# A change to a kernel

A Trainium2 kernel in Tile for eight cores. Each change is traced through the code before it is run; then its result is given, and at the end why.

## The inputs

From the reference program:

~~~python
kernel_name = 'mk_sandwich_d1_jaxref_r4_3895c6'
_drawn_inputs = setup_float32
def setup_float32(seed: int=0):
    np.random.seed(seed)
    _w = jnp.asarray
    def _L0_attn_setup():
        import jax, jax.numpy as jnp
        import numpy as np
        import math
        B, S, D = (4, 512, 256)
        H = 16
        HD = D // H
        DL = 64
        LAMBDA_DECAY = 0.01
        key = jax.random.key(0)
        ks = jax.random.split(key, 8)
        sc = lambda fan_in: 1.0 / math.sqrt(fan_in)
        return {'x': jax.random.normal(ks[0], (B, S, D), dtype=jnp.float32), 'W_q': jax.random.normal(ks[1], (D, D), dtype=jnp.float32) * sc(D), 'W_k': jax.random.normal(ks[2], (D, D), dtype=jnp.float32) * sc(D), 'W_v': jax.random.normal(ks[3], (D, D), dtype=jnp.float32) * sc(D), 'W_o': jax.random.normal(ks[4], (D, D), dtype=jnp.float32) * sc(D), 'W_down_kv': jax.random.normal(ks[5], (D, DL), dtype=jnp.float32) * sc(D), 'W_up_k': jax.random.normal(ks[6], (DL, D), dtype=jnp.float32) * sc(DL), 'W_up_v': jax.random.normal(ks[7], (DL, D), dtype=jnp.float32) * sc(DL)}
    _L0_attn_in = _L0_attn_setup()
    def _L0_ffn_setup():
        import jax, jax.numpy as jnp
        import numpy as np
        HIDDEN = 256
        N_ROUTED = 16
        N_SHARED = 2
        TOP_K = 2
        MID_R = HIDDEN // 4
        MID_S = HIDDEN // 2
        key = jax.random.key(0)
        ks = jax.random.split(key, 8)
        s = 0.02
        return {'x': jax.random.normal(ks[0], (2, 256, HIDDEN), dtype=jnp.float32), 'router_w': jax.random.normal(ks[1], (HIDDEN, N_ROUTED), dtype=jnp.float32) * s, 'wg_r': jax.random.normal(ks[2], (N_ROUTED, HIDDEN, MID_R), dtype=jnp.float32) * s, 'wu_r': jax.random.normal(ks[3], (N_ROUTED, HIDDEN, MID_R), dtype=jnp.float32) * s, 'wd_r': jax.random.normal(ks[4], (N_ROUTED, MID_R, HIDDEN), dtype=jnp.float32) * s, 'wg_s': jax.random.normal(ks[5], (N_SHARED, HIDDEN, MID_S), dtype=jnp.float32) * s, 'wu_s': jax.random.normal(ks[6], (N_SHARED, HIDDEN, MID_S), dtype=jnp.float32) * s, 'wd_s': jax.random.normal(ks[7], (N_SHARED, MID_S, HIDDEN), dtype=jnp.float32) * s}
    _L0_ffn_in = _L0_ffn_setup()
    _d = {'L0_attn_x': _L0_attn_in['x'], 'L0_attn_W_q': _L0_attn_in['W_q'], 'L0_attn_W_k': _L0_attn_in['W_k'], 'L0_attn_W_v': _L0_attn_in['W_v'], 'L0_attn_W_o': _L0_attn_in['W_o'], 'L0_attn_W_down_kv': _L0_attn_in['W_down_kv'], 'L0_attn_W_up_k': _L0_attn_in['W_up_k'], 'L0_attn_W_up_v': _L0_attn_in['W_up_v'], 'L0_ffn_router_w': _L0_ffn_in['router_w'], 'L0_ffn_wg_r': _L0_ffn_in['wg_r'], 'L0_ffn_wu_r': _L0_ffn_in['wu_r'], 'L0_ffn_wd_r': _L0_ffn_in['wd_r'], 'L0_ffn_wg_s': _L0_ffn_in['wg_s'], 'L0_ffn_wu_s': _L0_ffn_in['wu_s'], 'L0_ffn_wd_s': _L0_ffn_in['wd_s']}
    _x0 = _d['L0_attn_x']
    _d['L0_attn_x'] = jax.random.normal(jax.random.fold_in(jax.random.key(0), 1), (2, 2048, 256), dtype=_x0.dtype)
    del _x0
    return _d
def setup_float32(seed=0):
    import zlib
    import numpy as np
    out = dict(_drawn_inputs(seed))
    spreads = {}
    factors = {}
    for name, (base, spread) in spreads.items():
        noise = np.random.default_rng([zlib.crc32(name.encode()), seed]).standard_normal(out[name].shape)
        drawn = base * np.exp(spread * noise) if base else spread * noise
        out[name] = jnp.asarray(drawn.astype(out[name].dtype))
    for name, factor in factors.items():
        out[name] = (out[name] * factor).astype(out[name].dtype)
    return out
def setup_inputs():
    return {k: jnp.asarray(v).astype(jnp.bfloat16) for k, v in setup_float32(0).items()}
~~~

## The kernel

This version passes the check below.

~~~python
import math
from contextlib import ExitStack
import ml_dtypes
import numpy as np
import concourse.bass as bass
from concourse import mybir
F32 = mybir.dt.float32
BF = mybir.dt.bfloat16
I32 = mybir.dt.int32
I16 = mybir.dt.int16
U32 = mybir.dt.uint32
ALU = mybir.AluOpType
ACTF = mybir.ActivationFunctionType
AX = mybir.AxisListType
LAM = 0.01
EPS = 1e-5
LIMIT = 70.0
def input_shard_spec():
    return {"L0_attn_x": ("core_a", None, None)}
def _tables():
    t = np.zeros((4, 128, 12), np.float32)
    lq = math.log(1.0 / 16.0)
    for c in range(4):
        for p in range(128):
            before = p % 32 < 16
            row = [-LAM, lq] if before else [LAM, -LAM * 511 + lq]
            row += [LAM, -LAM * 511] if before else [-LAM, 0.0]
            row += [math.exp(LAM * 511) if before else 0.0, 0.0 if before else math.exp(LAM * 511)]
            for r in (1, 2, 3):
                if c + r < 4:
                    row.append(0.0 if before else math.exp(-LAM * (512 * r - 511)))
                else:
                    row.append(math.exp(-LAM * (512 * (4 - r) - 511)) if before else 0.0)
            t[c, p, : len(row)] = row
    return t
def kernel(tc, ins, outs):
    nc = tc.nc
    np_bf = ml_dtypes.bfloat16
    x = ins["L0_attn_x"]
    out = outs[0]
    tab_d = nc.inline_tensor(_tables(), name="facs")
    ident_d = nc.inline_tensor(np.eye(128).astype(np_bf), name="ident_bf")
    identf_d = nc.inline_tensor(np.eye(128).astype(np.float32), name="ident_f32")
    jj, ii = np.meshgrid(np.arange(128), np.arange(128), indexing="ij")
    dm_d = nc.inline_tensor(np.exp(-2 * LAM * np.maximum(jj - ii, 0)).astype(np.float32), name="dmat")
    blk = np.kron(np.eye(8), np.ones((16, 16))).astype(np.float32)
    blk_d = nc.inline_tensor(blk, name="blockmask")
    with ExitStack() as es:
        wp = es.enter_context(tc.sbuf_pool(name="wp", bufs=1))
        sb = es.enter_context(tc.sbuf_pool(name="sb", bufs=2))
        pp = es.enter_context(tc.sbuf_pool(name="pp", bufs=5))
        work = [0.0]
        def mm(o, lhsT, rhs, **kw):
            k, m = lhsT.shape[0], lhsT.free_size() if hasattr(lhsT, "free_size") else int(np.prod(lhsT.shape[1:]))
            work[0] += int(np.prod(o.shape[1:])) * k / 128 * m / 128
            nc.tensor.matmul(o, lhsT=lhsT, rhs=rhs, **kw)
        def tr(o, i, idt):
            work[0] += int(np.prod(o.shape[1:])) * i.shape[0] / 128
            nc.tensor.transpose(o, i, idt)
        def W(shape, dt, name):
            return wp.tile(shape, dt, name=name)
        xs = [W([128, 4, 256], BF, f"x{r}") for r in range(4)]
        pid = nc.sync.partition_id()
        def load_x(r):
            nc.sync.dma_start(
                out=xs[r][:],
                in_=x[0, bass.ds(((pid + r) % 4) * 512, 512), :].rearrange("(a p) d -> p a d", p=128),
            )
        wk = W([128, 2, 256], BF, "wk")
        wv = W([128, 2, 256], BF, "wv")
        wq = W([128, 2, 256], BF, "wq")
        wd = W([128, 2, 64], BF, "wd")
        wuk = W([64, 256], BF, "wuk")
        wuv = W([64, 256], BF, "wuv")
        ident = W([128, 128], BF, "ident")
        identf = W([128, 128], F32, "identf")
        tab = W([128, 12], F32, "tab")
        dm = W([128, 1, 128], F32, "dm")
        load_x(0)
        nc.scalar.dma_start(out=wk[:], in_=ins["L0_attn_W_k"][:, :].rearrange("(k p) d -> p k d", p=128))
        nc.scalar.dma_start(out=wv[:], in_=ins["L0_attn_W_v"][:, :].rearrange("(k p) d -> p k d", p=128))
        nc.scalar.dma_start(out=ident[:], in_=ident_d[:, :])
        nc.sync.dma_start(
            out=tab[:], in_=tab_d[bass.ds(pid % 4, 1), :, :].rearrange("a p f -> p (a f)")
        )
        nc.scalar.dma_start(out=wd[:], in_=ins["L0_attn_W_down_kv"][:, :].rearrange("(k p) d -> p k d", p=128))
        nc.scalar.dma_start(out=wq[:], in_=ins["L0_attn_W_q"][:, :].rearrange("(k p) d -> p k d", p=128))
        nc.sync.dma_start(out=wuk[:], in_=ins["L0_attn_W_up_k"][:, :])
        nc.sync.dma_start(out=wuv[:], in_=ins["L0_attn_W_up_v"][:, :])
        load_x(1)
        nc.sync.dma_start(out=dm[:, 0, :], in_=dm_d[:, :])
        load_x(2)
        load_x(3)
        wo = W([128, 2, 256], BF, "wo")
        rw = W([128, 2, 16], BF, "rw")
        wg = W([128, 2, 1280], BF, "wg")
        wu = W([128, 2, 1280], BF, "wu")
        wdn = W([128, 10, 256], BF, "wdn")
        nc.sync.dma_start(out=identf[:], in_=identf_d[:, :])
        nc.sync.dma_start(out=wo[:], in_=ins["L0_attn_W_o"][:, :].rearrange("(k p) n -> p k n", p=128))
        nc.sync.dma_start(out=rw[:], in_=ins["L0_ffn_router_w"][:, :].rearrange("(k p) e -> p k e", p=128))
        for dst, r_, s_ in ((wg, "L0_ffn_wg_r", "L0_ffn_wg_s"), (wu, "L0_ffn_wu_r", "L0_ffn_wu_s")):
            for k in range(2):
                nc.sync.dma_start(
                    out=dst[:, k, 0:1024].rearrange("p (e m) -> p e m", m=64),
                    in_=ins[r_][:, k * 128 : (k + 1) * 128, :].rearrange("e p m -> p e m"),
                )
                nc.sync.dma_start(
                    out=dst[:, k, 1024:1280].rearrange("p (e m) -> p e m", m=128),
                    in_=ins[s_][:, k * 128 : (k + 1) * 128, :].rearrange("e p m -> p e m"),
                )
        nc.sync.dma_start(
            out=wdn[:, 0:8, :],
            in_=ins["L0_ffn_wd_r"][:, :, :].rearrange("e m d -> (e m) d").rearrange("(t p) d -> p t d", p=128),
        )
        nc.sync.dma_start(out=wdn[:, 8:10, :], in_=ins["L0_ffn_wd_s"][:, :, :].rearrange("n p d -> p n d"))
        blk = W([128, 128], F32, "blk")
        nc.sync.dma_start(out=blk[:], in_=blk_d[:, :])
        es.enter_context(
            tc.manual_schedule(
                engines={
                    mybir.EngineType.PE,
                    mybir.EngineType.Activation,
                    mybir.EngineType.DVE,
                    mybir.EngineType.Pool,
                }
            )
        )
        zero = W([128, 128], BF, "zero")
        nc.gpsimd.memset(zero[:], 0.0)
        mhalf = W([128, 4], F32, "mhalf")
        nc.vector.memset(mhalf[:], -0.5)
        warm = W([128, 4], F32, "warm")
        io512 = W([128, 512], F32, "io512")
        nc.gpsimd.iota(io512[:], pattern=[[1, 512]], base=0, channel_multiplier=0, allow_small_or_imprecise_dtypes=True)
        io16 = io512[:, 0:16]
        facq = W([128, 512], F32, "facq")
        fack = W([128, 512], F32, "fack")
        vs = W([128, 16, 16, 32], BF, "vs")
        qs = W([128, 4, 512], BF, "qs")
        kp = W([128, 4, 512], BF, "kp")
        km = W([128, 4, 512], BF, "km")
        ko = W([128, 4, 3, 512], BF, "ko")
        def banks(pool):
            def get(dt=F32):
                return pool.tile([128, 512 if dt == F32 else 1024], dt, name="w", tag="w")[:]
            return get
        def dup(ap):
            p = ap.shape[0]
            n = ap.shape[1] // 16
            return ap.rearrange("p (h d) -> p h d", d=16).unsqueeze(2).to_broadcast([p, n, 2, 16])
        def stats(blocks, name):
            n = len(blocks)
            st = sb.tile([128, n, 6], F32, name=name + "st", tag=f"st{n}", bufs=4)
            mv = sb.tile([128, n, 2], F32, name=name + "mv", tag=f"mv{n}", bufs=8)
            for i in range(n):
                nc.vector.bn_stats(st[:, i, :], blocks[i])
            for i in range(n):
                nc.vector.bn_aggr(mv[:, i, :], st[:, i, :])
            ve = sb.tile([128, n], F32, name=name + "ve", tag=f"ve{n}", bufs=4)
            nc.vector.tensor_scalar(ve[:], mv[:, :, 1], EPS, None, op0=ALU.add)
            rs = sb.tile([128, n], F32, name=name + "rs", tag=f"rs{n}", bufs=8)
            nc.gpsimd.tensor_tensor(rs[:], ve[:], mhalf[:, 0:n], op=ALU.pow)
            return mv, rs
        xns = [W([128, 4, 256], BF, f"xn{r}") for r in range(4)]
        xnT = [W([128, 2, 512], BF, f"xnT{r}") for r in range(4)]
        xst = {}
        def x_stats(r, half):
            xst[r, half] = stats([xs[r][:, 2 * half + i, :] for i in range(2)], "x")
        st4 = W([128, 4, 6], F32, "st4")
        def x_stats4(r, half):
            for i in range(2):
                nc.vector.bn_stats(st4[:, 2 * half + i, :], xs[r][:, 2 * half + i, :])
            if half:
                mv = W([128, 4, 2], F32, f"mv4{r}")
                rs = W([128, 4], F32, f"rs4{r}")
                for i in range(4):
                    nc.vector.bn_aggr(mv[:, i, :], st4[:, i, :])
                nc.vector.tensor_scalar(rs[:], mv[:, :, 1], EPS, None, op0=ALU.add)
                nc.gpsimd.tensor_tensor(rs[:], rs[:], mhalf[:], op=ALU.pow)
                for h in range(2):
                    xst[r, h] = mv[:, 2 * h : 2 * h + 2, :], rs[:, 2 * h : 2 * h + 2]
        def x_norm(r, a, eng):
            mv, rs = xst[r, a // 2]
            i = a % 2
            eng.tensor_scalar(
                xns[r][:, a, :], xs[r][:, a, :], mv[:, i, 0:1], rs[:, i : i + 1], op0=ALU.subtract, op1=ALU.mult
            )
        def x_norm_act(r, a):
            mv, rs = xst[r, a // 2]
            i = a % 2
            nb = sb.tile([128, 1], F32, name="xnb", tag="xnb", bufs=4)
            nc.gpsimd.tensor_scalar(nb[:], mv[:, i, 0:1], rs[:, i : i + 1], -1.0, op0=ALU.mult, op1=ALU.mult)
            nc.scalar.activation(
                xns[r][:, a, :], xs[r][:, a, :], ACTF.Identity, bias=nb[:, 0:1], scale=rs[:, i : i + 1]
            )
        def x_trans(r, half, bk, copy):
            p = bk(BF)
            for k in range(2):
                for i in range(2):
                    a = 2 * half + i
                    tr(
                        p[:, k * 256 + i * 128 : k * 256 + i * 128 + 128], xns[r][:, a, k * 128 : (k + 1) * 128], ident[:]
                    )
            copy(
                xnT[r][:, :, half * 256 : half * 256 + 256],
                p[:, 0:512].rearrange("p (k n) -> p k n", k=2),
            )
        def prep_x(r, bk):
            p = bk(BF)
            for k in range(2):
                for a in range(4):
                    tr(p[:, k * 512 + a * 128 : k * 512 + a * 128 + 128], xns[r][:, a, k * 128 : (k + 1) * 128], ident[:])
            yield
            nc.vector.tensor_copy(xnT[r][:].rearrange("p k n -> p (k n)"), p)
        wck = W([128, 2, 512], BF, "wck")
        wcv = W([128, 2, 256], BF, "wcv")
        wqd = W([128, 2, 512], BF, "wqd")
        def proj(p, w, r, g, c0, c1):
            for k in range(2):
                mm(
                    p[:, 0 : c1 - c0],
                    lhsT=w[:, k, g * 128 : (g + 1) * 128],
                    rhs=xnT[r][:, k, c0:c1],
                    start=k == 0,
                    stop=k == 1,
                )
        def k_out(dst, p, c0, c1, col):
            nc.vector.scalar_tensor_tensor(
                dst, p, tab[:, col : col + 1], fack[:, c0:c1], op0=ALU.mult, op1=ALU.mult
            )
        def prep_k0(g, bk):
            p = bk()
            proj(p, wck, 0, g, 0, 512)
            yield
            k_out(kp[:, g, 0:256], p[:, 0:256], 0, 256, 4)
            k_out(km[:, g, 128:512], p[:, 128:512], 128, 512, 5)
        def prep_k0_rest(g, bk):
            p = bk()
            proj(p, wck, 0, g, 256, 512)
            yield
            k_out(kp[:, g, 256:512], p[:, 0:256], 256, 512, 4)
        def prep_k(r, g, bk):
            p = bk()
            proj(p, wck, r, g, 0, 512)
            yield
            k_out(ko[:, g, r - 1, :], p, 0, 512, 5 + r)
        def prep_q(g0, half, bk):
            p = bk()
            c = slice(half * 256, half * 256 + 256)
            for g in range(2):
                proj(p[:, g * 256 : (g + 1) * 256], wqd, 0, g0 + g, c.start, c.stop)
            yield
            nc.vector.tensor_tensor(
                qs[:, g0 : g0 + 2, c],
                p.rearrange("p (g n) -> p g n", g=2),
                facq[:, c].unsqueeze(1).to_broadcast([128, 2, 256]),
                op=ALU.mult,
            )
        def prep_v(r, half, bk, copy):
            p = bk()
            for a in range(4):
                for k in range(2):
                    mm(
                        p[:, a * 128 : (a + 1) * 128],
                        lhsT=xnT[r][:, k, a * 128 : (a + 1) * 128],
                        rhs=wcv[:, k, half * 128 : half * 128 + 128],
                        start=k == 0,
                        stop=k == 1,
                    )
            yield
            copy(
                vs[:, 4 * r : 4 * r + 4, 8 * half : 8 * half + 8, 0:16],
                p.rearrange("p (a h d) -> p a h d", a=4, d=16),
            )
        units = [
            [(a, g) for g in (0, 1) for a in (0, 1)],
            [(a, g) for g in (2, 3) for a in (0, 1)],
            [(2, g) for g in range(4)],
            [(3, g) for g in range(4)],
        ]
        order = []
        for u, pairs in enumerate(units):
            if u < 2:
                order += [(a, g, r, h) for r in range(4) for a, g in pairs for h in range(4)]
            else:
                order += [(a, g, r, h) for a, g in pairs for r in range(4) for h in range(4)]
        slot = {ag: (u, i) for u, pairs in enumerate(units) for i, ag in enumerate(pairs)}
        tiles = []
        while order:
            n = 3 - len(tiles) % 2
            tiles.append(order[:n])
            order = order[n:]
        accs = {}
        def qk(ps, t, ti):
            n = 3 - ti % 2
            s = ps.tile([128, n, 512], F32, name="s", tag=f"s{n}")
            pt = pp.tile([128, n, 512], BF, name="p", tag=f"p{n}")
            for kk in range(4):
                for i, (a, g, r, h) in enumerate(t):
                    rows = slice(32 * h, 32 * h + 32)
                    cols = slice(kk * 128, kk * 128 + 128)
                    if r == 0:
                        kt = (kp if kk <= a else km)[rows, g, cols]
                    else:
                        kt = ko[rows, g, r - 1, cols]
                    mm(
                        s[:, i, cols], lhsT=kt, rhs=qs[rows, g, a * 128 : (a + 1) * 128], start=True, stop=True
                    )
            own = [i for i, (a, g, r, h) in enumerate(t) if r == 0]
            while own:
                n = sum(1 for i in own if t[i][0] == t[own[0]][0])
                a, i = t[own[0]][0], own[0]
                v = s[:, i : i + n, a * 128 : (a + 1) * 128]
                nc.vector.tensor_tensor(v, v, dm[:].to_broadcast([128, n, 128]), op=ALU.mult)
                own = own[n:]
            return pt, lambda: nc.scalar.activation(pt[:, 0 : len(t), :], s[:, 0 : len(t), :], ACTF.Exp)
        ready = {}
        def keep_warm(acc):
            for h in range(4):
                mm(
                    acc[32 * h : 32 * h + 32, :],
                    lhsT=zero[:, 0:32],
                    rhs=wck[:, 0, :],
                    start=False,
                    stop=False,
                    skip_group_check=True,
                )
        credit = [0.0]
        boost = {4: 2, 5: 2, 28: 2, 30: 2, 52: 2, 54: 2} | {i: 1 for i in range(68, 101, 4)} | {i: 1 for i in range(79, 92, 2)} | {79: 2, 81: 2}
        def pace(ti):
            credit[0] = min(credit[0] + work[0] - 1300, 500)
            work[0] = 0
            if accs and not flushed[0]:
                n = boost.get(ti, 0)
                while n > 0 or credit[0] < -256:
                    keep_warm(accs[max(accs)])
                    credit[0] += work[0]
                    work[0] = 0
                    n -= 1
            elif accs and max(accs) < 2:
                p = mbank()
                for _ in range(3):
                    mm(p, lhsT=zero[:], rhs=wck[:, 0, :], start=True, stop=True, skip_group_check=True)
            flushed[0] = False
        ready = {}
        left = {u: 16 for u in range(4)}
        flushed = [False]
        def open_acc(u):
            accs[u] = ps.tile([128, 512], F32, name="acc", tag="acc")
            mm(accs[u][:], lhsT=zero[:], rhs=wck[:, 0, :], start=True, stop=False, skip_group_check=True)
        def pv(t, pt):
            for i, b in enumerate(t):
                a, g, r, h = b
                ready.setdefault((a, g, r), {})[h] = pt[:, i, :]
                if len(ready[a, g, r]) < 4:
                    continue
                u, c = slot[a, g]
                if u not in accs:
                    open_acc(u)
                for kk in range(4):
                    for hh, p in ready[a, g, r].items():
                        mm(
                            accs[u][32 * hh : 32 * hh + 32, c * 128 : (c + 1) * 128],
                            lhsT=vs[:, 4 * r + kk, 4 * g + hh, :],
                            rhs=p[:, kk * 128 : (kk + 1) * 128],
                            start=False,
                            stop=(r, kk) == (3, 3),
                            skip_group_check=True,
                        )
                del ready[a, g, r]
                left[u] -= 1
                if u == 3 and r == 3:
                    yield u, [(a, g)]
                elif left[u] == 0:
                    flushed[0] = True
                    yield u, units[u]
        osb = [W([128, 256], BF, f"o_{a}") for a in range(4)]
        oexact = W([128, 4, 256], BF, "oexact")
        unsafe = W([128, 1], I32, "unsafe")
        def merge(a, c0, c1):
            nc.vector.copy_predicated(
                osb[a][:, c0:c1], unsafe[:].to_broadcast([128, c1 - c0]), oexact[:, a, c0:c1]
            )
        wckc = W([128, 2, 256], BF, "wckc")
        safe = W([128, 2], F32, "safe")
        ones = W([128, 128], F32, "ones")
        def bound(hf, bk):
            gram = sb.tile([128, 2, 128], BF, name="gram", tag="gram")
            z = sb.tile([128, 1], F32, name="z", tag="z")
            p = bk()
            for j, w in enumerate((wq, wckc)):
                for k in range(2):
                    c = w[:, k, hf * 128 : (hf + 1) * 128]
                    mm(p[:, j * 128 : (j + 1) * 128], lhsT=c, rhs=c, start=k == 0, stop=k == 1)
            nc.vector.tensor_tensor(
                gram[:],
                p[:, 0:256].rearrange("p (j n) -> p j n", j=2),
                blk[:].unsqueeze(1).to_broadcast([128, 2, 128]),
                op=ALU.mult,
            )
            yield
            p = bk()
            for j in range(2):
                mm(p[:, j * 128 : (j + 1) * 128], lhsT=gram[:, j, :], rhs=gram[:, 1 - j, :], start=True, stop=True)
            t = sb.tile([128, 2, 128], F32, name="gg", tag="gg")
            nc.vector.tensor_copy(t[:, 0, :], p[:, 0:128])
            nc.vector.scalar_tensor_tensor(
                t[:, 1, :], t[:, 0, :], 1.0, p[:, 128:256], op0=ALU.mult, op1=ALU.mult, accum_out=z[:]
            )
            yield
            p = bk()
            mm(p[:, 0:1], lhsT=blk[:], rhs=z[:], start=True, stop=True)
            nc.vector.tensor_scalar(safe[:, hf : hf + 1], p[:, 0:1], (LIMIT / 16) ** 4, None, op0=ALU.is_le)
            del p
            yield
        def verdict(bk):
            p = bk()
            mm(p[:, 0:2], lhsT=ones[:], rhs=safe[:], start=True, stop=True)
            cnt = W([128, 1], F32, "cnt")
            nc.vector.reduce_sum(cnt[:], p[:, 0:2], axis=AX.X)
            nc.vector.tensor_scalar(unsafe[:], cnt[:], 255.5, None, op0=ALU.is_lt)
        def exact(ps):
            after = W([128, 4, 512], I16, "every_2")
            dmT = W([128, 128], F32, "dmT")
            p = ps.tile([128, 512], F32, name="m0", tag="m0")
            nc.tensor.transpose(p[:, 0:128], dm[:, 0, :], identf[:])
            nc.vector.tensor_copy(dmT[:], p[:, 0:128])
            nc.vector.memset(km[:, :, 0:128], 0.0)
            for a in range(4):
                nc.vector.tensor_scalar(after[:, a, :], io512[:], 128.0 * a + 127.5, None, op0=ALU.is_gt)
            hmask = W([128, 4], F32, "hmask")
            for h in range(4):
                nc.vector.reduce_max(hmask[:, h : h + 1], identf[:, 32 * h : 32 * h + 32], axis=AX.X)
            P = W([128, 2048], BF, "every_0")
            PT = W([128, 16, 128], BF, "every_1")
            mx = W([128, 4], F32, "mxex")
            def head(a, g, h):
                q = sb.tile([128, 128], BF, name="qex", tag="qex")
                nc.vector.tensor_scalar(
                    q[:],
                    qs[:, bass.ds(g, 1), bass.ds(a * 128, 128)].rearrange("p o n -> p (o n)"),
                    hmask[:, bass.ds(h, 1)],
                    None,
                    op0=ALU.mult,
                )
                s3 = ps.tile([128, 3, 512], F32, name="s", tag="s3")
                s2 = ps.tile([128, 2, 512], F32, name="s", tag="s2")
                for i, w in enumerate((kp, km)):
                    kt = w[:, bass.ds(g, 1), :].rearrange("p o n -> p (o n)")
                    nc.tensor.matmul(s2[:, i, :], lhsT=q[:], rhs=kt, start=True, stop=True)
                for r in range(3):
                    kt = ko[:, bass.ds(g, 1), r, :].rearrange("p o n -> p (o n)")
                    nc.tensor.matmul(s3[:, r, :], lhsT=q[:], rhs=kt, start=True, stop=True)
                own = s2[:, 0, :]
                nc.vector.copy_predicated(
                    own, after[:, bass.ds(a, 1), :].rearrange("p o n -> p (o n)"), s2[:, 1, :]
                )
                diag = s2[:, 0, bass.ds(a * 128, 128)]
                nc.vector.tensor_tensor(diag, diag, dmT[:], op=ALU.mult)
                nc.vector.reduce_max(mx[:, 0:1], own, axis=AX.X)
                nc.vector.reduce_max(mx[:, 1:2], s3[:].rearrange("p r n -> p (r n)"), axis=AX.X)
                nc.vector.tensor_scalar(mx[:, 0:1], mx[:, 0:1], mx[:, 1:2], -1.0, op0=ALU.max, op1=ALU.mult)
                nc.scalar.activation(P[:, 0:512], own, ACTF.Exp, bias=mx[:, 0:1])
                nc.scalar.activation(P[:, 512:2048], s3[:].rearrange("p r n -> p (r n)"), ACTF.Exp, bias=mx[:, 0:1])
                for i in range(2):
                    p = ps.tile([128, 1024], BF, name=f"m{i}", tag=f"m{i}")
                    for j in range(8):
                        b = 8 * i + j
                        nc.tensor.transpose(p[:, j * 128 : (j + 1) * 128], P[:, b * 128 : (b + 1) * 128], ident[:])
                    nc.vector.tensor_copy(PT[:, 8 * i : 8 * i + 8, :].rearrange("p j n -> p (j n)"), p[:])
                o = s2[:, 1, 0:32]
                for b in range(16):
                    v = vs[:, b, bass.ds(g * 4 + h, 1), :].rearrange("p o d -> p (o d)")
                    nc.tensor.matmul(o, lhsT=PT[:, b, :], rhs=v, start=b == 0, stop=b == 15)
                nc.vector.reciprocal(mx[:, 2:3], o[:, 16:17])
                nc.vector.tensor_scalar(
                    oexact[:, bass.ds(a, 1), bass.ds(g * 64 + h * 16, 16)].rearrange("p o d -> p (o d)"),
                    o[:, 0:16],
                    mx[:, 2:3],
                    None,
                    op0=ALU.mult,
                )
            with tc.For_i(0, 4) as a:
                with tc.For_i(0, 4) as g:
                    with tc.For_i(0, 4) as h:
                        head(a, g, h)
        def norm(u, pairs, bk):
            c0, n = slot[pairs[0]][1], len(pairs)
            t = sb.tile([128, 512], F32, name="u", tag="u", bufs=5)
            nc.vector.tensor_copy(t[:, 0 : n * 128], accs[u][:, c0 * 128 : (c0 + n) * 128])
            yield "p"
            p = bk()
            for i in range(n):
                tr(p[:, i * 128 : (i + 1) * 128], t[:, i * 128 : (i + 1) * 128], identf[:])
            yield "v"
            v = p[:, 0 : n * 128].rearrange("p (h d) -> p h d", d=32)
            rc = sb.tile([128, 16], F32, name="rc", tag="rc")
            nc.vector.reciprocal(rc[:, 0 : 4 * n], v[:, :, 16])
            by = {}
            for i, (a, g) in enumerate(pairs):
                by.setdefault(a, []).append((i, g))
            for a, l in by.items():
                st = l[1][0] - l[0][0] if len(l) > 1 else 1
                m = len(l)
                i0, g0 = l[0]
                vv = p[:, 0:512].rearrange("p (c h d) -> p c h d", h=4, d=32)[:, i0 : i0 + st * (m - 1) + 1 : st, :, 0:16]
                rr = rc[:].rearrange("p (c h) -> p c h", h=4)[:, i0 : i0 + st * (m - 1) + 1 : st, :]
                nc.vector.tensor_tensor(
                    osb[a][:, g0 * 64 : (g0 + m) * 64].rearrange("p (c h d) -> p c h d", h=4, d=16),
                    vv,
                    rr.unsqueeze(3).to_broadcast([128, m, 4, 16]),
                    op=ALU.mult,
                )
                if u:
                    merge(a, 0 if u == 1 else g0 * 64, (g0 + m) * 64)
        xnb, x2Ts, mvs1 = {}, {}, {}
        late = []
        def front(blocks, bk):
            def T(a, shape, dt, name):
                return W(shape, dt, f"{name}_{a}")
            n = len(blocks)
            def turn_(srcs):
                p = bk(BF)
                for i, src in enumerate(srcs):
                    for k in range(2):
                        c = i * 256 + k * 128
                        tr(p[:, c : c + 128], src[:, k * 128 : (k + 1) * 128], ident[:])
                return p
            yield "p"
            p = turn_([osb[a] for a in blocks])
            yield "v"
            oT = sb.tile([128, 2, 256], BF, name="oT", tag="oT")
            nc.vector.tensor_copy(oT[:, 0:n, :].rearrange("p a n -> p (a n)"), p[:, 0 : n * 256])
            del p
            yield "p"
            yb = bk()
            ys = [yb[:, i * 256 : (i + 1) * 256] for i in range(n)]
            for i in range(n):
                for k in range(2):
                    mm(ys[i], lhsT=oT[:, i, k * 128 : (k + 1) * 128], rhs=wo[:, k, :], start=k == 0, stop=k == 1)
            yield "v"
            m1 = [stats([y], "y") for y in ys]
            yield "v"
            zs = []
            for a, y, (mv1, rs1) in zip(blocks, ys, m1):
                x1s = T(a, [128, 256], F32, "x1s")
                nc.vector.scalar_tensor_tensor(x1s[:], y, rs1[:, 0:1], xs[0][:, a, :], op0=ALU.mult, op1=ALU.add)
                zs.append(stats([x1s[:]], "z"))
                xnb[a] = x1s
            del ys, y, yb
            yield "v"
            if n > 1:
                yield "v"
                yield "v"
            x2s = []
            for a, (mv, rs), (mv1, rs1) in zip(blocks, zs, m1):
                x2 = T(a, [128, 256], BF, "x2")
                nc.vector.tensor_scalar(x2[:], xnb[a][:], mv[:, 0, 0:1], rs[:, 0:1], op0=ALU.subtract, op1=ALU.mult)
                x2s.append(x2)
                mvs1[a] = T(a, [128, 1], F32, "m1")
                nc.vector.tensor_tensor(mvs1[a][:], mv1[:, 0, 0:1], rs1[:, 0:1], op=ALU.mult)
            yield "p"
            p = turn_(x2s)
            yield "v"
            x2T = sb.tile([128, 4, 128], BF, name="x2T", tag="x2T")
            nc.vector.tensor_copy(x2T[:, 0 : 2 * n, :].rearrange("p a n -> p (a n)"), p[:, 0 : n * 256])
            for i, a in enumerate(blocks):
                x2Ts[a] = x2T[:, 2 * i : 2 * i + 2, :]
            del p
        everys = {}
        fins = []
        def collect(a):
            everys[a] = W([128, 8, 256], BF, f"every_{a}")
            return tc.collective(replica_groups=[list(range(8))], shared_outs=[everys[a][:]], sems=1)
        def send(cc, a, fin):
            (recv,) = cc.sems
            cc.remote_dma_broadcast_einops(everys[a][:], fin[:], remote_sem=recv, repeat="R p f -> S p R f")
            cc.wait_inc(recv, 16, acquire=[everys[a][:]])
        def store(a):
            o = out[:, :, :].rearrange("z s d -> (z s) d").rearrange("(r a p) d -> p r a d", r=8, p=128)
            nc.sync.dma_start(out=o[:, :, a, :], in_=everys[a][:])
        def ffn(a, bk):
            def T(shape, dt, name):
                return W(shape, dt, f"{name}_{a}")
            def mid(p, c, w, m, cnt):
                for i in range(cnt):
                    for k in range(2):
                        mm(
                            p[:, c + i * 128 : c + (i + 1) * 128],
                            lhsT=w[:, k, (m + i) * 128 : (m + i + 1) * 128],
                            rhs=x2Ts[a][:, k, :],
                            start=k == 0,
                            stop=k == 1,
                        )
                return p[:, c : c + cnt * 128]
            def gate(p, m, cnt):
                gp = mid(p, 0, wg, m, cnt)
                th = sb.tile([128, 512], F32, name="th", tag="th")
                nc.scalar.activation(th[:, 0 : cnt * 128], gp, ACTF.Tanh, scale=0.5)
                return gp, th
            def silu2(gp, th):
                w = gp.shape[1]
                t1 = sb.tile([128, 512], BF, name="t1", tag="t1")
                nc.vector.scalar_tensor_tensor(t1[:, 0:w], th[:, 0:w], 1.0, gp, op0=ALU.add, op1=ALU.mult)
                return t1
            hT = T([128, 10, 128], BF, "hT")
            def hv(m, cnt):
                return hT[:, m : m + cnt, :].rearrange("p a n -> p (a n)")
            comb = T([128, 16], BF, "comb")
            def topk():
                top = T([128, 8], F32, "top")
                idx = T([128, 8], U32, "idx")
                sm = T([128, 1], F32, "sm")
                den = T([128, 1], F32, "den")
                idf = T([128, 2], F32, "idf")
                wt = T([128, 2], F32, "wt")
                cb = T([128, 2, 16], F32, "cb")
                nc.vector.max_with_indices(top[:], idx[:], e[:])
                nc.vector.reduce_sum(sm[:], e[:], axis=AX.X)
                nc.vector.reduce_sum(den[:], top[:, 0:2], axis=AX.X)
                nc.vector.tensor_copy(idf[:], idx[:, 0:2])
                nc.vector.scalar_tensor_tensor(den[:], sm[:], 1e-9, den[:], op0=ALU.mult, op1=ALU.add)
                nc.vector.reciprocal(den[:], den[:])
                nc.gpsimd.tensor_scalar(wt[:], top[:, 0:2], den[:, 0:1], 0.5, op0=ALU.mult, op1=ALU.mult)
                for j in range(2):
                    nc.gpsimd.tensor_scalar(
                        cb[:, j, :], io16, idf[:, j : j + 1], wt[:, j : j + 1], op0=ALU.is_equal, op1=ALU.mult
                    )
                nc.gpsimd.tensor_tensor(comb[:], cb[:, 0, :], cb[:, 1, :], op=ALU.add)
            yield "pp"
            x1s = xnb[a]
            g8 = gate(bk(), 8, 2)
            p = bk()
            lp = p[:, 256:272]
            for k in range(2):
                mm(lp, lhsT=x2Ts[a][:, k, :], rhs=rw[:, k, :], start=k == 0, stop=k == 1)
            u8 = mid(p, 0, wu, 8, 2)
            yield "v"
            mx = T([128, 1], F32, "mx")
            nc.vector.reduce_max(mx[:], lp, axis=AX.X)
            e = T([128, 16], F32, "e")
            nc.vector.tensor_scalar(e[:], lp, mx[:, 0:1], None, op0=ALU.subtract)
            nc.scalar.activation(e[:], e[:], ACTF.Exp)
            t1 = silu2(*g8)
            nc.vector.scalar_tensor_tensor(hv(8, 2), t1[:, 0:256], 0.5, u8, op0=ALU.mult, op1=ALU.mult)
            del p, lp, g8, u8
            yield "pp"
            g0 = gate(bk(), 0, 4)
            u0 = mid(bk(), 0, wu, 0, 4)
            yield "w"
            if a == 3:
                topk()
            t1 = silu2(*g0)
            t20 = sb.tile([128, 512], BF, name="t20", tag="t20")
            nc.vector.tensor_tensor(t20[:], t1[:], u0, op=ALU.mult)
            del g0, u0
            if a < 3:
                topk()
            yield "pp"
            g4 = gate(bk(), 4, 4)
            u4 = mid(bk(), 0, wu, 4, 4)
            yield "w"
            t1 = silu2(*g4)
            t24 = sb.tile([128, 512], BF, name="t24", tag="t24")
            nc.vector.tensor_tensor(t24[:], t1[:], u4, op=ALU.mult)
            del g4, u4
            yield "pp"
            def spread(m):
                cp = bk()
                for i in range(4):
                    for j in range(2):
                        e_ = 2 * (m + i) + j
                        mm(
                            cp[64 * j : 64 * j + 64, i * 128 : (i + 1) * 128],
                            lhsT=comb[:, e_ : e_ + 1].to_broadcast([128, 64]),
                            rhs=ident[:],
                            start=True,
                            stop=True,
                            skip_group_check=True,
                        )
                return cp
            c0, c4 = spread(0), spread(4)
            yield "w"
            nc.vector.tensor_tensor(hv(0, 4), t20[:], c0, op=ALU.mult)
            nc.vector.tensor_tensor(hv(4, 4), t24[:], c4, op=ALU.mult)
            del c0, c4
            yield "p"
            y = bk()[:, 0:256]
            for j, m in enumerate((8, 9, 0, 1, 2, 3, 4, 5, 6, 7)):
                mm(y, lhsT=hT[:, m, :], rhs=wdn[:, m, :], start=j == 0, stop=m == 7)
            def last_stats():
                mv2, rs2 = stats([y], "y")
                yc = T([128, 256], F32, "yc")
                nc.vector.tensor_scalar(yc[:], y, mv2[:, 0, 0:1], None, op0=ALU.subtract)
                nc.vector.tensor_scalar(x1s[:], x1s[:], mvs1[a][:, 0:1], None, op0=ALU.subtract)
                late.append(lambda: finish(yc, rs2))
            def finish(yc, rs2):
                fin = T([128, 256], BF, "fin")
                nc.vector.scalar_tensor_tensor(fin[:], yc[:], rs2[:, 0:1], x1s[:], op0=ALU.mult, op1=ALU.add)
                if a == 3:
                    fins.append(fin)
                    return
                with collect(a) as cc:
                    send(cc, a, fin)
                store(a)
            late.append(last_stats)
        V, S, G = nc.vector, nc.scalar, nc.gpsimd
        with tc.psum_pool(name="pw", bufs=7) as pw:
            bk = banks(pw)
            S.activation(warm[:], mhalf[:], ACTF.Exp)
            pj = bk()
            def warmup(n):
                for _ in range(n):
                    mm(
                        pj[:, 0:256], lhsT=wk[:, 0, 0:128], rhs=wv[:, 0, :], start=True, stop=True, skip_group_check=True
                    )
            def run(g):
                for _ in g:
                    pass
            def wq_dup(k):
                S.copy(wqd[:, k, :].rearrange("p (h t d) -> p h t d", t=2, d=16), dup(wq[:, k, :]))
            wkvT = W([128, 2, 256], BF, "wkvT")
            p = bk()
            for dt_ in range(2):
                for k in range(2):
                    o = p[:, dt_ * 256 + k * 128 : dt_ * 256 + (k + 1) * 128]
                    mm(o, lhsT=wk[:, k, dt_ * 128 : (dt_ + 1) * 128], rhs=ident[:], start=True, stop=False)
                    mm(o, lhsT=wv[:, k, dt_ * 128 : (dt_ + 1) * 128], rhs=ident[:], start=False, stop=True)
            S.copy(wkvT[:].rearrange("p a b -> p (a b)"), p)
            S.activation(fack[:], io512[:], ACTF.Exp, bias=tab[:, 3:4], scale=tab[:, 2:3])
            x_stats(0, 0)
            x_stats(0, 1)
            wcT = W([64, 256], BF, "wcT")
            warmup(2)
            p = bk()
            for dt_ in range(2):
                mm(p[0:64, 0:256], lhsT=wd[:, dt_, :], rhs=wkvT[:, dt_, :], start=dt_ == 0, stop=dt_ == 1)
            S.copy(wcT[:], p[0:64, 0:256])
            S.activation(facq[:], io512[:], ACTF.Exp, bias=tab[:, 1:2], scale=tab[:, 0:1])
            warmup(2)
            pw0, pw1, pwv = bk(), bk(), bk()
            mm(pw0, lhsT=wcT[:, 0:128], rhs=dup(wuk[:]), start=True, stop=True)
            mm(pw1, lhsT=wcT[:, 128:256], rhs=dup(wuk[:]), start=True, stop=True)
            S.copy(wck[:, 0, :], pw0)
            for a in range(4):
                x_norm(0, a, V)
            wq_dup(0)
            x_trans(0, 0, bk, S.copy)
            S.copy(wck[:, 1, :], pw1)
            x_stats4(1, 0)
            x_trans(0, 1, bk, V.tensor_copy)
            for k in range(2):
                mm(
                    pwv[:, k * 256 : (k + 1) * 256], lhsT=wcT[:, k * 128 : (k + 1) * 128], rhs=wuv[:], start=True, stop=True
                )
            wq_dup(1)
            G.memset(vs[:, 0:4, :, 16:32], 1.0)
            x_stats4(1, 1)
            S.copy(wcv[:].rearrange("p k n -> p (k n)"), pwv)
            for a in range(2):
                x_norm_act(1, a)
            pk, pq = bk(), bk()
            proj(pk, wck, 0, 0, 0, 512)
            k_out(kp[:, 0, 0:128], pk[:, 0:128], 0, 128, 4)
            k_out(km[:, 0, 128:512], pk[:, 128:512], 128, 512, 5)
            for g in range(2):
                proj(pq[:, g * 256 : (g + 1) * 256], wqd, 0, g, 0, 256)
            V.tensor_tensor(qs[:, 0, 0:128], pq[:, 0:128], facq[:, 0:128], op=ALU.mult)
            V.tensor_tensor(qs[:, 0, 128:256], pq[:, 128:256], facq[:, 128:256], op=ALU.mult)
            k_out(kp[:, 0, 128:256], pk[:, 128:256], 128, 256, 4)
            V.tensor_tensor(qs[:, 1, 0:256], pq[:, 256:512], facq[:, 0:256], op=ALU.mult)
            for _ in range(2):
                mm(pj, lhsT=zero[:], rhs=wck[:, 0, :], start=True, stop=True, skip_group_check=True)
            x_norm(1, 2, V)
            x_norm(1, 3, V)
        G.memset(vs[:, 4:8, :, 16:32], 1.0)
        def chain(*gs):
            for g_ in gs:
                yield from g_
        pend = []
        lanes = [[], []]
        new = []
        done = [0]
        def ends(n):
            a_ = done[0]
            b_ = a_ + sum(len(t) for t, _ in pend[:n])
            return a_ // 64 != b_ // 64 or (a_ >= 192 and a_ // 16 != b_ // 16)
        def drain():
            done[0] += len(pend[0][0])
            t, pt = pend.pop(0)
            for u, pairs in pv(t, pt):
                nrm = norm(u, pairs, mbank)
                kind = next(nrm)
                if u == 1:
                    nrm = chain(nrm, front([0, 1], mbank), ffn(0, mbank), ffn(1, mbank))
                elif u == 2:
                    nrm = chain(nrm, iter(("v", "v")), front([2], mbank), ffn(2, mbank))
                new.append((u == 3, [nrm, kind]))
        def advance(lane, kinds):
            if lane and lane[0][1] in kinds:
                kind = lane[0][1]
                lane[0][1] = next(lane[0][0], None)
                if lane[0][1] is None:
                    lane.pop(0)
                return kind
        def step_v():
            l_ = late.pop(0) if late else None
            while new:
                i, e_ = new.pop(0)
                lanes[i].append(e_)
            did = [advance(lane, ("v", "w")) for lane in lanes]
            if l_:
                l_()
            return not l_ and did[0] != "w"
        def step_t():
            left_ = len(lanes[0])
            if advance(lanes[0], ("p", "pp")) != "pp":
                if len(lanes[0]) < left_:
                    advance(lanes[0], ("p",))
                else:
                    advance(lanes[1], ("p",))
        turn = [0]
        tags = ["m0", "m1"]
        def mbank(dt=F32):
            turn[0] = (turn[0] + 1) % len(tags)
            tag = tags[turn[0]]
            return ps.tile([128, 512 if dt == F32 else 1024], dt, name=tag, tag=tag)[:]
        bk = mbank
        with tc.psum_pool(name="ps", bufs=1, reuse_waits="tile") as ps:
            def x_half(r, half):
                x_stats(r, half)
                x_norm(r, 2 * half, G)
                if half:
                    G.memset(vs[:, 4 * r : 4 * r + 4, :, 16:32], 1.0)
            def guard_setup():
                G.memset(oexact[:], 0.0)
                G.memset(ones[:], 1.0)
                G.tensor_copy(
                    wckc[:].rearrange("p k (h d) -> p k h d", d=16),
                    wck[:].rearrange("p k (h t d) -> p k h t d", t=2, d=16)[:, :, :, 0, :],
                )
            VC = V.tensor_copy
            b0, b1 = bound(0, bk), bound(1, bk)
            prep = {
                1: [prep_k0(1, bk), prep_x(1, bk)],
                3: [prep_k(1, 0, bk), prep_k(1, 1, bk)],
                5: [prep_v(0, 0, bk, VC), prep_v(1, 0, bk, VC)],
                7: [prep_x(2, bk)],
                9: [prep_k(2, 0, bk), prep_k(2, 1, bk)],
                11: [prep_v(2, 0, bk, VC), prep_q(2, 0, bk)],
                13: [prep_k0(2, bk), prep_x(3, bk)],
                15: [prep_k(3, 0, bk), prep_k(3, 1, bk)],
                17: [prep_v(3, 0, bk, VC), prep_k0(3, bk)],
                19: [prep_v(0, 1, bk, VC), prep_k(1, 2, bk)],
                21: [prep_k(1, 3, bk), prep_v(1, 1, bk, VC)],
                23: [prep_k(2, 2, bk), prep_k(2, 3, bk)],
                25: [prep_v(2, 1, bk, VC), prep_k0_rest(0, bk)],
                29: [prep_k(3, 2, bk), prep_k(3, 3, bk)],
                31: [prep_v(3, 1, bk, VC), prep_k0_rest(1, bk)],
                33: [prep_k0_rest(2, bk), prep_k0_rest(3, bk)],
                35: [prep_q(0, 1, bk), prep_q(2, 1, bk)],
            }
            guard = (37, 39, 41)
            halves = {2: (2, 0), 3: (2, 1), 8: (3, 0), 9: (3, 1)}
            evict = []
            for ti, t in enumerate(tiles):
                pt, exp = qk(ps, t, ti)
                pend.append((t, pt))
                if ti % 2 == 0 or ti in prep:
                    exp()
                if ti == 50:
                    flag = nc.values_load(unsafe[0:1, 0:1], min_val=0, max_val=1)
                    with tc.If(flag == 1):
                        exact(ps)
                while evict:
                    next(evict.pop(0), None)
                if ti == 1:
                    open_acc(0)
                if ti - 2 in halves:
                    r, half = halves[ti - 2]
                    x_norm(r, 2 * half + 1, V)
                if ti in halves:
                    x_half(*halves[ti])
                if ti == 33:
                    guard_setup()
                early = ti % 2 == 0 and ti > 5 and ends(len(pend) - 2)
                light = False if early else step_v()
                if ti % 2 == 0:
                    while ti > 5 and len(pend) > 2 and not flushed[0]:
                        drain()
                    if early:
                        light = step_v()
                    if light and not late and (not lanes[0] or lanes[0][0][1] in ("p", "pp")):
                        advance(lanes[1], ("p",))
                elif ti in prep:
                    for g_ in prep[ti]:
                        next(g_)
                        evict.append(g_)
                    if ti == 1:
                        next(evict.pop(0), None)
                elif ti in guard:
                    next(b0)
                    next(b1)
                elif ti == 43:
                    verdict(bk)
                else:
                    step_t()
                if ti % 2 and ti not in prep:
                    exp()
                pace(ti)
            while pend:
                drain()
            tags[:] = ["s3", "s2", "m0", "m1", "acc"]
            turn[0] = 1
            def spin(n):
                p = mbank()
                for _ in range(n):
                    mm(p, lhsT=zero[:], rhs=wck[:, 0, :], start=True, stop=True, skip_group_check=True)
            for _, e_ in new:
                lanes[1].append(e_)
            new.clear()
            for lane in lanes:
                while lane:
                    advance(lane, ("p", "pp", "v", "w"))
            spins = {1: 2, 3: 15}
            last = chain(front([3], mbank), ffn(3, mbank))
            def advance_to(steps):
                for i in steps:
                    if next(last, None) is None:
                        break
                    if i == 2:
                        while late:
                            late.pop(0)()
                    if spins.get(i):
                        spin(spins[i])
            advance_to(range(14))
            with collect(3) as cc:
                advance_to(range(14, 20))
                while late:
                    late.pop(0)()
                send(cc, 3, fins[0])
            store(3)
~~~

## The check

Each version is built for the chip and then run in the instruction-level simulator with its race detector on. The run must end, and the outputs must be finite and agree with the reference within bounds. A version can fail by a data race, a semaphore race, a deadlock, NaN or inf, wrong values, a read of memory that it has not written, or a refusal by the build. The simulator fills memory that was never written with NaN and refuses most reads of bytes that still belong to an earlier tile. Tile gives a tile its slot at its first write; tiles of one tag take their slots in the order in which the code first writes them, while other ready work may be reordered; a deadlock over slots is found when the kernel is built.

## Change 1, to the kernel above

~~~diff
--- before.py
+++ after.py
@@ -922,8 +922,9 @@
             new.clear()
             for lane in lanes:
                 while lane:
-                    advance(lane, ("p", "pp", "v", "w"))
-            spins = {1: 2, 3: 15}
+                    if advance(lane, ("p", "pp", "v", "w")) in ("p", "pp"):
+                        spin(2)
+            spins = {1: 2, 3: 10}
             last = chain(front([3], mbank), ffn(3, mbank))
             def advance_to(steps):
                 for i in steps:
~~~

### Trace

1. Hunk, drain loop at the tail: each `advance` that returns "p" or "pp" is now followed by `spin(2)`. Each call takes one more tile through `mbank()` from `tags = ["s3", "s2", "m0", "m1", "acc"]` and issues two PE matmuls on it. Hunk, `spins`: entry 3 goes from 15 to 10 matmuls, with the same single tile.

2. Are the new matmul's operands legal and written? `mm(p, lhsT=zero[:], rhs=wck[:, 0, :], start=True, stop=True, ...)` has `zero` from a memset and `wck[:, 0, :]` from `S.copy`, both long before. Output is 512 fp32, one bank. Nobody reads it. `spin` is defined above the loop and `ps` is still open. Legal. The 15 to 10 change only drops five overwrites of a scratch tile.

3. The rotation of slots matters, because `ps` has `bufs=1` and each tag has one slot. `turn[0] = 1` and `mbank` increments first, so the order is m0, m1, acc, s3, s2, m0. Which generators are still alive at the tail?

4. There are 256 entries in tiles of 3 and 2, hence 103 tiles, ti 0 to 102. Unit 1 finishes with tile 50, drained at ti 52; its chain of 30 segments takes p/pp only at odd ti. By hand: norm p at 53, front p at 55, 57 and 63, `ffn(0)` p/pp at 65, 67, 69, 71, 73, `ffn(1)` at 75, 77, 79, 81, 83.

5. Unit 2 finishes with tile 76, drained at ti 78. Its chain starts at ti 83, where lane 0 shortens and `step_t` advances again. Then v at 84, 85, 86; p 87, v 88, p 89, v 90, 91, 92, p 93, v 94, pp 95, v 96, pp 97, w 98, pp 99, w 100, pp 101, w 102. What is left is the last "p" of `ffn(2)`: `y = bk()[:, 0:256]`, the ten matmuls and `late.append(last_stats)`.

6. Unit 3 yields after entries 208, 224, 240 and 256: drained at ti 84, 92, 98 and in the tail. The third arrives at 98, and from 98 to 102 lane 0 does only w and pp, so neither `step_t` nor the `light` branch advances lane 1. At the tail lane 1 holds two norms, g=2 and g=3, both at "p".

7. Tail before the change: y of `ffn(2)` m0, norm g=2 m1, norm g=3 acc. Then `advance_to`: i=0 reaches the first yield; i=1 `turn_` takes s3, `spin(2)` takes s2; i=2 does the `oT` copy and then `late.pop(0)()` reads y in m0. The next tile, at i=3, is m0, after that read. It fits exactly.

8. Tail after the change: y m0, spin m1; norm g=2 acc, spin s3; norm g=3 s2, spin m0. The last spin wants m0 while `last_stats` for y has not yet been issued. The loop never pops `late`; only `if i == 2` in `advance_to` does.

9. Could that be merely a wait? The spin's first write of m0 needs all accesses to y finished, including `bn_stats` and the `yc` `tensor_scalar` in `last_stats`. PE and DVE are both in `manual_schedule`, so their order is the code's. DVE's order from there: the norm g=3 tail (reads s2, written by PE before the spin, fine), then at i=2 `nc.vector.tensor_copy(oT...)`, then `last_stats`. The `oT` copy reads the transposes that `turn_` issues on PE at i=1, behind the spin in PE's queue.

10. The cycle: spin on m0 waits for `last_stats` on DVE; `last_stats` stands behind the `oT` copy; that copy waits for the `turn_` transposes; those stand behind the spin. The Trainium skill's PSUM page says MATMULs start and complete in program order, and its TensorE page says that only LDWEIGHTS is pulled ahead; at the build it is `manual_schedule` that keeps PE from stepping around the spin. DVE is strict FIFO.

11. Is the count in step 5 fragile? The "p" that makes y would have to have run before ti 102 for y's read to be moved out; odd-only p steps exclude that. The old rotation fitting to the tile in step 7 agrees with the count.

12. Other places: `collect(3)` and `spins` give no further hazard before this. Weighing: the slot cycle on m0 is certain, as both queues are in fixed order, and it is met before any value is compared. The forecast is a deadlock over a slot, found at build.

Verdict before the run: it deadlocks (chance of passing: 4 in 100).

### Result

The version deadlocked.

~~~text
concourse.bass_interp.DeadlockException: Deadlock detected!
Tile m0_3933 (needed by I-3934, InstMatmult from kernel.py::56) is waiting for a slot of tag 'm0' (without tag= or offset=, a tile's tag is its name) of pool 'ps' (bufs=1); all of that tag's slots are held by m0_3908.
If the tiles on a line above must be live at the same time, raise bufs= for their tag or give some of them another tag.
Core 0, ins I-3935, InstMatmult from kernel.py::56 deadlocked waiting for instruction I-3934, InstMatmult from kernel.py::56 to start in instruction I-3935
Core 0, ins I-3941, InstMatmult from kernel.py::59 deadlocked waiting for instruction I-3935, InstMatmult from kernel.py::56 to start in instruction I-3941
Core 0, ins I-3942, InstMatmult from kernel.py::59 deadlocked waiting for instruction I-3941, InstMatmult from kernel.py::59 to start in instruction I-3942
Core 0, ins I-3944, InstMatmult from kernel.py::56 deadlocked waiting for instruction I-3942, InstMatmult from kernel.py::59 to start in instruction I-3944
Core 0, ins I-3945, InstMatmult from kernel.py::56 deadlocked waiting for instruction I-3944, InstMatmult from kernel.py::56 to start in instruction I-3945
Core 0, ins I-3947, InstTensorCopy from kernel.py::534 deadlocked waiting for instruction I-3942, InstMatmult from kernel.py::59 to complete in instruction I-3947
Core 0, ins I-3947, InstTensorCopy from kernel.py::534 deadlocked waiting for instruction I-3941, InstMatmult from kernel.py::59 to complete in instruction I-3947
Core 0, ins I-3950, InstBNStats from kernel.py::157 deadlocked waiting for instruction I-3947, InstTensorCopy from kernel.py::534 to start in instruction I-3950
Core 0, ins I-3951, InstBNStatsAggregate from kernel.py::159 deadlocked waiting for instruction I-3950, InstBNStats from kernel.py::157 to complete in instruction I-3951
Core 0, ins I-3953, InstTensorScalarPtr from kernel.py::161 deadlocked waiting for instruction I-3951, InstBNStat
~~~

## Trying a fix

Steps 8 to 10 found it: the matmul I-3934 is the third added `spin(2)`, needing m0_3933 while y of `ffn(2)` holds m0_3908; I-3941, I-3942 and I-3947 close the cycle. A repair must issue `last_stats` before `mbank()` wraps; the loop does that and keeps every spin.

~~~diff
--- before.py
+++ after.py
@@ -925,4 +925,6 @@
                     if advance(lane, ("p", "pp", "v", "w")) in ("p", "pp"):
                         spin(2)
+                    if late:
+                        late.pop(0)()
             spins = {1: 2, 3: 10}
             last = chain(front([3], mbank), ffn(3, mbank))
~~~

`last_stats` now enters DVE's queue after the first spin, so m0 frees without the `oT` copy. The next tiles run m1, acc, s3, s2, m0, and each earlier reader is issued before its tag returns. `finish` for block 2 moves ahead of both norms' DVE tails and needs only y's statistics; the order of statistics tiles and collectives stays. The moved collective is the main remaining risk, and a small one. Chance of passing: 92 in 100.

The patched version passed the check.

The run confirms that issuing `last_stats` inside the lane loop frees m0 in time, with every added spin kept; nothing was run on a chip. The patch cures the fault. It gives up the deferral of `last_stats` and `finish` for block 2 behind the `oT` copy. The forecast's "needs only y's statistics" is false: `finish` also reads `yc` and `x1s`. Its "must issue `last_stats` before `mbank()` wraps" is too strict: by the rule below, issuing it later in the code but ahead of the `oT` copy would break this cycle too. No other place needs mending.

## Why change 1 failed

The deciding rule comes from the code: `bufs=1` gives each tag of `ps` one slot, and `manual_schedule` fixes the order of PE and DVE. A tile may therefore return to a tag only after the earlier tile's last reader has been issued, or where nothing ahead of that reader depends on the newcomer. Before the change the rotation met this: m0 came round again at i=3, after the `late` loop at i=2.

On a chip. The build stops while the instructions are being ordered, so no program exists and nothing reaches a chip.

The trace in hindsight. Steps 7 to 10 decided it, and they hold but for one word in step 8: `if i == 2` is not the only place that pops `late`. The `while late` loop inside `collect(3)` pops it too, but comes too late to free m0. A recount gives 103 tiles, 30 segments for the chain of unit 1, and the last "p" of `ffn(2)` with two norms left for the tail; m0 comes round again at the sixth tile, counting y's as the first. Counting one id per tile and per instruction from y's tile reaches the third spin's tile at the number the message prints.

The result settles that y had not been read when the tail began (step 11) and fits the two norms of step 6. The patched version changes only when the entries of `late` are issued, and it passes, which bears out step 8. The trace named no second fault, and none showed.

To carry over. When a change adds an allocation to a rotation over single-slot tags, list every tile taken until a tag recurs. Check that the last reader of its previous tile is already issued, or that nothing ahead of that reader waits for the new tile. Include deferred readers such as those in `late`.
